# Pre-norm FFT attention with running sums, then a gated fp8-weight feed-forward

A Trainium2 kernel in Tile, and a series of changes to it. Each change is traced through the code, then its result is given.

The kernel handles 16 chunks of 128 rows in a software-pipelined loop: each chunk is normalised, transposed on the tensor engine and projected with weights into which `fold_in` has multiplied the forward transform. Vector, scalar and GpSimd instructions normalise each head's spectrum, triangular matmuls with a carried row form the running sum, and `project` with `finish` adds the attention result and stores it to `y_all`. Between these steps and during the first `ffn` call the feed-forward weights are rounded to fp8 values, and `ffn` runs per batch with activations split into high and low `F32R` parts. PSUM's eight banks are shared by tags "acc" (4), "b" (2) and "tp" (2). Tile derives the waits from the accesses, under `tc.manual_schedule()`, and a tag's slot is reused once the last reader of its earlier tile is done.

## The reference

~~~python
import numpy as np
import jax
import jax.numpy as jnp
def _softmax(x, axis=-1):
    return jax.nn.softmax(x, axis=axis)
def _gelu(x):
    return jax.nn.gelu(x, approximate=True)
def _silu(x):
    return jax.nn.silu(x)
def _sigmoid(x):
    return jax.nn.sigmoid(x)
def _layernorm(x, axis=-1, eps=1e-05):
    m = jnp.mean(x, axis=axis, keepdims=True)
    v = jnp.var(x, axis=axis, keepdims=True)
    return (x - m) / jnp.sqrt(v + eps)
def _scatter_add(tgt, idx, src, axis=0):
    return tgt.at[idx].add(src)
def _segment_sum(src, seg, n):
    return jax.ops.segment_sum(src, seg, n)
kernel_name = 'mk_seq_preln_d1_jaxref_r4_29c9e0'
def setup_inputs(seed: int=0):
    np.random.seed(seed)
    _w = jnp.asarray
    def _L0_attn_setup():
        import jax, jax.numpy as jnp
        import numpy as np
        NUM_HEADS = 16
        def _l2_normalize_complex(z):
            n = jnp.sqrt(jnp.sum(jnp.abs(z) ** 2, axis=-1, keepdims=True))
            return z / n
        key = jax.random.key(seed)
        k1, k2, k3, k4 = jax.random.split(key, 4)
        B, S, D = (4, 1024, 512)
        scale = 1.0 / np.sqrt(D)
        return {'x': jax.random.normal(k1, (B, S, D), dtype=jnp.float32), 'W_q': jax.random.normal(k2, (D, D), dtype=jnp.float32) * scale, 'W_kv': jax.random.normal(k3, (D, D), dtype=jnp.float32) * scale, 'W_o': jax.random.normal(k4, (D, D), dtype=jnp.float32) * scale}
    _L0_attn_in = _L0_attn_setup()
    def _L0_ffn_setup():
        import jax, jax.numpy as jnp
        import numpy as np
        B, S, H, I = (1, 64, 512, 1536)
        def _quantized_matmul(x, w, scale):
            wq = w.astype(jnp.float8_e4m3fn).astype(x.dtype)
            y = jnp.einsum('bsi,io->bso', x, wq)
            return y * scale
        key = jax.random.key(seed)
        ks = jax.random.split(key, 7)
        return {'x': jax.random.normal(ks[0], (B, S, H), dtype=jnp.float32), 'gate_w': jax.random.normal(ks[1], (H, I), dtype=jnp.float32) * 0.02, 'up_w': jax.random.normal(ks[2], (H, I), dtype=jnp.float32) * 0.02, 'down_w': jax.random.normal(ks[3], (I, H), dtype=jnp.float32) * 0.02, 'gate_scale': jax.random.uniform(ks[4], (I,), dtype=jnp.float32, minval=0.5, maxval=1.5), 'up_scale': jax.random.uniform(ks[5], (I,), dtype=jnp.float32, minval=0.5, maxval=1.5), 'down_scale': jax.random.uniform(ks[6], (H,), dtype=jnp.float32, minval=0.5, maxval=1.5)}
    _L0_ffn_in = _L0_ffn_setup()
    _d = {'L0_attn_x': _L0_attn_in['x'], 'L0_attn_W_q': _L0_attn_in['W_q'], 'L0_attn_W_kv': _L0_attn_in['W_kv'], 'L0_attn_W_o': _L0_attn_in['W_o'], 'L0_ffn_gate_w': _L0_ffn_in['gate_w'], 'L0_ffn_up_w': _L0_ffn_in['up_w'], 'L0_ffn_down_w': _L0_ffn_in['down_w'], 'L0_ffn_gate_scale': _L0_ffn_in['gate_scale'], 'L0_ffn_up_scale': _L0_ffn_in['up_scale'], 'L0_ffn_down_scale': _L0_ffn_in['down_scale']}
    _x0 = _d['L0_attn_x']
    _d['L0_attn_x'] = jax.random.normal(jax.random.fold_in(jax.random.key(seed), 1), (4, 512, 512), dtype=_x0.dtype)
    del _x0
    return _d
def reference(L0_attn_x, L0_attn_W_q, L0_attn_W_kv, L0_attn_W_o, L0_ffn_gate_w, L0_ffn_up_w, L0_ffn_down_w, L0_ffn_gate_scale, L0_ffn_up_scale, L0_ffn_down_scale):
    def _L0_attn_ref(x, W_q, W_kv, W_o):
        import jax, jax.numpy as jnp
        import numpy as np
        NUM_HEADS = 16
        def _l2_normalize_complex(z):
            n = jnp.sqrt(jnp.sum(jnp.abs(z) ** 2, axis=-1, keepdims=True))
            return z / n
        B, S, D = x.shape
        H = NUM_HEADS
        hd = D // H
        q = (x @ W_q.T).reshape(B, S, H, hd)
        kv = (x @ W_kv.T).reshape(B, S, H, hd)
        qf = jnp.fft.fft(q, axis=-1)
        kvf = jnp.fft.fft(kv, axis=-1)
        qf = _l2_normalize_complex(qf)
        kvf = _l2_normalize_complex(kvf)
        kvf = jnp.cumsum(kvf, axis=1)
        qv = qf * kvf
        values_hat = jnp.fft.ifft(qv, axis=-1).real.astype(x.dtype)
        values_hat = values_hat.reshape(B, S, D)
        return values_hat @ W_o.T
    def _L0_ffn_ref(x, gate_w, up_w, down_w, gate_scale, up_scale, down_scale):
        import jax, jax.numpy as jnp
        import numpy as np
        B, S, H, I = (1, 64, 512, 1536)
        def _quantized_matmul(x, w, scale):
            wq = w.astype(jnp.float8_e4m3fn).astype(x.dtype)
            y = jnp.einsum('bsi,io->bso', x, wq)
            return y * scale
        gate = jax.nn.silu(_quantized_matmul(x, gate_w, gate_scale))
        up = _quantized_matmul(x, up_w, up_scale)
        fuse = gate * up
        return _quantized_matmul(fuse, down_w, down_scale)
    x = L0_attn_x
    x = x + _L0_attn_ref(_layernorm(x, axis=-1), L0_attn_W_q, L0_attn_W_kv, L0_attn_W_o)
    x = x + _L0_ffn_ref(_layernorm(x, axis=-1), L0_ffn_gate_w, L0_ffn_up_w, L0_ffn_down_w, L0_ffn_gate_scale, L0_ffn_up_scale, L0_ffn_down_scale)
    return x
_drawn_inputs = setup_inputs
def setup_inputs(seed=0):
    import zlib
    import numpy as np
    out = dict(_drawn_inputs(seed))
    spreads = {}
    factors = {}
    for name, (base, spread) in spreads.items():
        noise = np.random.default_rng([zlib.crc32(name.encode()), seed]).standard_normal(out[name].shape)
        drawn = base * np.exp(spread * noise) if base else spread * noise
        out[name] = jnp.asarray(drawn.astype(out[name].dtype))
    for name, factor in factors.items():
        out[name] = (out[name] * factor).astype(out[name].dtype)
    return out
~~~

## The kernel

This version passes the check below.

~~~python
from contextlib import ExitStack
import concourse.bass as bass
import concourse.tile as tile
from concourse import mybir
from concourse._compat import with_exitstack
F32 = mybir.dt.float32
I32 = mybir.dt.int32
F32R = mybir.dt.float32r
AF = mybir.ActivationFunctionType
ALU = mybir.AluOpType
AX = mybir.AxisListType
PSUM = bass.MemoryType.PSUM
P = 128
HD = 32
HK = HD // 2
EPS = 1e-5
E4M3_MIN_NORMAL = 2.0**-6
E4M3_OVERFLOW = 464.0
ROUNDER = 1.5 * 2.0**20
DOWN = 2.0**-40
HUGE = 2.0**127
@with_exitstack
def tile_fft_attention_then_fp8_ffn(
    ctx: ExitStack,
    tc: tile.TileContext,
    x: bass.AP,
    w_q: bass.AP,
    w_kv: bass.AP,
    w_oT: bass.AP,
    gate_w: bass.AP,
    up_w: bass.AP,
    down_w: bass.AP,
    gate_scale: bass.AP,
    up_scale: bass.AP,
    down_scale: bass.AP,
    tables: bass.AP,
    out: bass.AP,
):
    nc = tc.nc
    B, S, D = x.shape
    FF = gate_w.shape[1]
    H = D // HD
    KC = D // P
    MC = FF // P
    TC = S // P
    NB = FF // S
    ctx.enter_context(tc.manual_schedule())
    const = ctx.enter_context(tc.tile_pool(name="const", bufs=1))
    big = ctx.enter_context(tc.tile_pool(name="big", bufs=6))
    work = ctx.enter_context(tc.tile_pool(name="work", bufs=2))
    ps = ctx.enter_context(tc.tile_pool(name="ps", bufs=2, space=PSUM))
    dram = ctx.enter_context(tc.tile_pool(name="dram", bufs=1, space=bass.MemoryType.DRAM))
    chunks = [(b, c) for b in range(B) for c in range(TC)]
    N = len(chunks)
    tab = const.tile([P, 4, P], F32, name="tab")
    nc.sync.dma_start(tab[:, :2, :], tables[:, :2, :])
    fwd, ident, inv, tri = (tab[:, i, :] for i in range(4))
    xt = {}
    def load_x(i):
        b, c = chunks[i]
        t = work.tile([P, D], F32, tag="x", name=f"x_{b}_{c}", bufs=6)
        nc.sync.dma_start(t, x[b, c * P : (c + 1) * P, :])
        xt[i] = t
    def big_tile(name, dtype=F32):
        return big.tile([P, KC, D], dtype, tag="big", name=name)
    raw = []
    for i, w in enumerate((w_q, w_kv, w_oT)):
        t = big_tile(f"raw{i}")
        for j in range(KC):
            nc.sync.dma_start(t[:, j, :], w[j * P : (j + 1) * P, :])
            if (i, j) == (0, 1):
                load_x(0)
        raw.append(t)
        if i == 0:
            load_x(1)
        elif i == 1:
            nc.sync.dma_start(tab[:, 2:, :], tables[:, 2:, :])
            load_x(2)
    gus = const.tile([P, 2, MC], F32, name="gus")
    dsc = const.tile([P, D], F32, name="dsc")
    nc.scalar.dma_start(gus[:, 0, :], gate_scale)
    nc.scalar.dma_start(gus[:, 1, :], up_scale)
    nc.scalar.dma_start(dsc, down_scale.partition_broadcast(P))
    over = const.tile([P, 1], F32, name="over")
    nc.gpsimd.memset(over, -E4M3_OVERFLOW * DOWN * HUGE)
    table = const.tile([P, 1], F32, name="table")
    nc.gpsimd.memset(table, 0.0)
    nc.scalar.activation(table, table, AF.Silu)
    nhalf = const.tile([P, H], F32, name="nhalf")
    nc.gpsimd.memset(nhalf, -0.5)
    tri_r = const.tile([P, P], F32R, name="tri_r")
    wg = const.tile([P, KC, FF], F32R, name="wg")
    wu = const.tile([P, KC, FF], F32R, name="wu")
    wd = const.tile([P, MC, D], F32R, name="wd")
    y_all = dram.tile([B, TC, P, D], F32, name="y_all")
    wq = big_tile("wq")
    wkv = big_tile("wkv")
    wo = big_tile("wo")
    def fold_in(w, r):
        pw = [ps.tile([P, D], F32, tag="acc", name=f"pw{i}", bufs=4) for i in range(KC)]
        for j in range(KC):
            for i in range(KC):
                nc.tensor.matmul(
                    pw[i][:, j * P : (j + 1) * P],
                    lhsT=r[:, j, i * P : (i + 1) * P],
                    rhs=fwd,
                    start=True,
                    stop=True,
                )
        for i in range(KC):
            (nc.scalar.copy, nc.vector.tensor_copy)[i % 2](w[:, i, :], pw[i])
    def fold_out(w, r):
        for j in range(KC):
            pw = ps.tile([P, D], F32, tag="acc", name="pw", bufs=4)
            nc.tensor.matmul(pw, lhsT=inv, rhs=r[:, j, :], start=True, stop=True)
            nc.scalar.copy(w[:, j, :], pw)
    U1 = 12
    QN = 1024
    QH = QN // D
    units = []
    for n in range(NB):
        for dst, src in ((wg, gate_w), (wu, up_w), (wd, down_w)):
            for k in range(0, KC, QH):
                if src is down_w:
                    to = dst[:, n * KC + k : n * KC + k + QH, :]
                else:
                    to = dst[:, k : k + QH, n * D : (n + 1) * D]
                units.append((to, src, n, k))
    staged = {}
    quant = {}
    def load_unit(u):
        _, src, n, k = units[u]
        if k == 0:
            t = big_tile("rawf")
            if src is down_w:
                rows = src[n * KC * P : (n + 1) * KC * P, :]
            else:
                rows = src[:, n * D : (n + 1) * D]
            nc.sync.dma_start(t, rows.rearrange("(k p) n -> p k n", p=P))
            staged[u] = staged[u + 1] = t
    def quant_abs(u):
        if u >= len(units):
            return
        k = units[u][3]
        w = staged[u][:, k : k + QH, :]
        a = work.tile([P, QH, D], F32, tag="qa", name=f"qa_{u}")
        nc.scalar.activation(a, w, AF.Abs, scale=DOWN)
        quant[u] = (w, a)
    def quant_step(u):
        if u not in quant:
            return
        w, a = quant[u]
        m = work.tile([P, QH, D], F32, tag="qm", name=f"qm_{u}", bufs=1)
        nc.vector.tensor_scalar(
            m.bitcast(I32), a.bitcast(I32), 0x7F800000, None, ALU.bitwise_and
        )
        if u < U1:
            nc.scalar.activation(a, a, AF.Identity, scale=HUGE, bias=over)
        else:
            nc.gpsimd.tensor_scalar(a, a, -E4M3_OVERFLOW * DOWN, HUGE, ALU.add, ALU.mult)
        quant[u] = (w, a, m)
    def quant_floor(u):
        if u in quant:
            _, a, m = quant[u]
            nc.vector.scalar_tensor_tensor(m, a, E4M3_MIN_NORMAL * DOWN, m, ALU.max, ALU.max)
    def quant_round(u, part=None):
        if u in quant:
            w, a, m = quant[u]
            if part != 1:
                nc.vector.scalar_tensor_tensor(a, m, ROUNDER / DOWN, w, ALU.mult, ALU.add)
            if part != 0:
                nc.vector.scalar_tensor_tensor(
                    units[u][0], m, -ROUNDER / DOWN, a, ALU.mult, ALU.add
                )
    def stats(src, name):
        st = work.tile([P, 6], F32, tag="st6", name=f"st_{name}", bufs=3)
        nc.vector.bn_stats(st, src)
        mv = work.tile([P, 2], F32, tag="mv", name=f"mv_{name}", bufs=5)
        nc.vector.bn_aggr(mv, st)
        rstd = work.tile([P, 1], F32, tag="rstd", name=f"rstd_{name}", bufs=5)
        nc.vector.tensor_scalar(rstd, mv[:, 1:2], EPS, None, ALU.add)
        nc.gpsimd.tensor_tensor(rstd, rstd, nhalf[:, 0:1], ALU.pow)
        return mv, rstd
    def normed(src, mv_rstd, name):
        mv, rstd = mv_rstd
        xn = work.tile([P, D], F32, tag="xn", name=f"xn_{name}", bufs=3)
        nc.vector.tensor_scalar(xn, src, mv[:, 0:1], rstd, ALU.subtract, ALU.mult)
        return xn
    def transpose(src, name):
        pt = ps.tile([P, KC, P], F32, tag="tp", name=f"pt_{name}")
        for k in range(KC):
            nc.tensor.transpose(pt[:, k, :], src[:, k * P : (k + 1) * P], ident)
        return pt
    def heads(t):
        return t.rearrange("p (h f) -> p h f", f=HD)
    st_x, xns, xnTs, pqs, sss, rns, qns, kns, carries, cums, qvs, qvTs, pos = (
        {} for _ in range(13)
    )
    def nm(i):
        return "%d_%d" % chunks[i]
    def x_stats(i):
        st_x[i] = stats(xt[i], f"a{nm(i)}")
    def x_norm(i):
        xns[i] = normed(xt[i], st_x.pop(i), f"a{nm(i)}")
    def x_transpose(i):
        pt = transpose(xns.pop(i), f"a{nm(i)}")
        xnTs[i] = work.tile([P, KC, P], F32, tag="T", name=f"xnT_{nm(i)}", bufs=3)
        nc.scalar.copy(xnTs[i], pt)
    def spectrum(i, j):
        if j == 1:
            pqs[i] = {}
        pq = ps.tile([P, D], F32, tag="acc", name=f"pq{j}_{nm(i)}", bufs=4)
        w = (wq, wkv)[j]
        for k in range(KC):
            nc.tensor.matmul(
                pq, lhsT=xnTs[i][:, k, :], rhs=w[:, k, :], start=k == 0, stop=k == KC - 1
            )
        pqs[i][j] = pq
    def squares(i, j):
        sq = work.tile([P, D], F32, tag="tmp", name=f"sq{j}_{nm(i)}")
        nc.scalar.activation(sq, pqs[i][j], AF.Square)
        ss = work.tile([P, H], F32, tag=f"ss{j}", name=f"ss{j}_{nm(i)}")
        nc.vector.tensor_reduce(ss, heads(sq), AX.X, ALU.add)
        sss[i, j] = ss
    def norms(i, j):
        rns[i, j] = work.tile([P, H], F32, tag=f"rn{j}", name=f"rn{j}_{nm(i)}")
        nc.gpsimd.tensor_tensor(rns[i, j], sss.pop((i, j)), nhalf, ALU.pow)
    def scaled(i, j, t):
        nc.vector.tensor_tensor(
            heads(t),
            heads(pqs[i][j]),
            rns[i, j].unsqueeze(2).to_broadcast([P, H, HD]),
            ALU.mult,
        )
    def k_scaled(i):
        kn = work.tile([P, D], F32, tag="kn", name=f"kn_{nm(i)}")
        scaled(i, 1, kn)
        if i in carries:
            row = carries.pop(i)
            nc.vector.tensor_tensor(kn[:1, :], kn[:1, :], row, ALU.add)
        kh = work.tile([P, D], F32R, tag="kh", name=f"kh_{nm(i)}", bufs=3)
        kl = work.tile([P, D], F32R, tag="kl", name=f"kl_{nm(i)}", bufs=3)
        nc.scalar.copy(kh, kn)
        kns[i] = (kn, kh, kl)
    def k_low(i):
        kn, kh, kl = kns[i]
        nc.vector.tensor_tensor(kl, kn, kh.bitcast(F32), ALU.subtract)
    def q_scaled(i):
        qns[i] = work.tile([P, D], F32, tag="qn", name=f"qn_{nm(i)}")
        scaled(i, 0, qns[i])
    def running(i):
        cum = ps.tile([P, D], F32, tag="b", name=f"cum_{nm(i)}")
        for n, v in enumerate(kns[i][1:]):
            nc.tensor.matmul(cum, lhsT=tri_r, rhs=v, start=n == 0, stop=n == 1)
        cums[i] = cum
    def carry(i):
        if chunks[i][1] + 1 < TC:
            end = work.tile([P, D], F32, tag="end", name=f"end_{nm(i)}")
            nc.scalar.copy(end[P - 32 :, :], cums[i][P - 32 :, :])
            row = work.tile([1, D], F32, tag="row", name=f"row_{nm(i)}")
            nc.scalar.dma_start(row, end[P - 1 :, :])
            carries[i + 1] = row
    def products(i):
        qn, cum = qns.pop(i), cums.pop(i)
        qv = work.tile([P, D], F32, tag="qv", name=f"qv_{nm(i)}")
        cross = work.tile([P, D], F32, tag="cross", name=f"cross_{nm(i)}", bufs=1)
        qh, ch, xh = heads(qn), heads(cum), heads(cross)
        nc.vector.tensor_tensor(qv, qn, cum, ALU.mult)
        nc.vector.tensor_tensor(xh[:, :, :HK], qh[:, :, :HK], ch[:, :, HK:], ALU.mult)
        nc.vector.tensor_tensor(xh[:, :, HK:], qh[:, :, HK:], ch[:, :, :HK], ALU.mult)
        qvs[i] = (qv, cross)
    def combined(i):
        qv, cross = qvs[i]
        vh, xh = heads(qv), heads(cross)
        nc.gpsimd.tensor_tensor(
            vh[:, :, 1:HK], vh[:, :, 1:HK], vh[:, :, HK + 1 :], ALU.subtract
        )
        nc.gpsimd.tensor_tensor(
            vh[:, :, HK + 1 :], xh[:, :, 1:HK], xh[:, :, HK + 1 :], ALU.add
        )
    def v_transpose(i):
        pt = transpose(qvs.pop(i)[0], f"v{nm(i)}")
        qvTs[i] = work.tile([P, KC, P], F32, tag="T", name=f"qvT_{nm(i)}", bufs=3)
        nc.scalar.copy(qvTs[i], pt)
    def project(i):
        po = ps.tile([P, D], F32, tag="b", name=f"po_{nm(i)}")
        qvT = qvTs.pop(i)
        for k in range(KC):
            nc.tensor.matmul(
                po, lhsT=qvT[:, k, :], rhs=wo[:, k, :], start=k == 0, stop=k == KC - 1
            )
        pos[i] = po
    def finish(i):
        b, c = chunks[i]
        y = xt.pop(i)
        nc.vector.tensor_tensor(y, pos.pop(i), y, ALU.add)
        nc.sync.dma_start(y_all[b, c], y)
    ys, yhs, yls, st_y = {}, {}, {}, {}
    def load_y(b):
        ys[b] = big_tile(f"ys_{b}")
        nc.sync.dma_start(ys[b], y_all[b].rearrange("c p d -> p c d"))
    def y_stats(b, c):
        st_y[b, c] = stats(ys[b][:, c, :], f"f{b}_{c}")
    def y_norm(b, c):
        if c == 0:
            yhs[b] = big_tile(f"yh_{b}", F32R)
            yls[b] = big_tile(f"yl_{b}", F32R)
        xns["y", b, c] = normed(ys[b][:, c, :], st_y.pop((b, c)), f"f{b}_{c}")
    def y_transpose(b, c):
        pt = transpose(xns.pop(("y", b, c)), f"f{b}_{c}")
        s = slice(c * P, (c + 1) * P)
        hi, lo = yhs[b][:, :, s], yls[b][:, :, s]
        nc.scalar.copy(hi, pt)
        nc.vector.tensor_tensor(lo, pt, hi.bitcast(F32), ALU.subtract)
    def ffn(b, on_pe, between, behind):
        yh, yl = yhs.pop(b), yls.pop(b)
        y = ys.pop(b)
        fused = {}
        pd = []
        for m in range(MC + 1):
            if m < MC:
                pgu = []
                for j, w in enumerate((wg, wu)):
                    p = ps.tile([P, S], F32, tag="b", name=f"gu{j}_{b}_{m}")
                    for k in range(KC):
                        for v in (yh, yl):
                            nc.tensor.matmul(
                                p,
                                lhsT=w[:, k, m * P : (m + 1) * P],
                                rhs=v[:, k, :],
                                start=k == 0 and v is yh,
                                stop=k == KC - 1 and v is yl,
                            )
                    pgu.append(p)
                    if j == 0:
                        on_pe(m, 0)
                g = work.tile([P, S], F32, tag="tmp", name=f"g_{b}_{m}")
                nc.scalar.activation(g, pgu[0], AF.Silu, scale=gus[:, 0, m : m + 1])
                f = work.tile([P, S], F32, tag="qn", name=f"f_{b}_{m}")
                nc.vector.scalar_tensor_tensor(
                    f, pgu[1], gus[:, 1, m : m + 1], g, ALU.mult, ALU.mult
                )
                fh = work.tile([P, S], F32R, tag="kh", name=f"fh_{b}_{m}", bufs=3)
                fl = work.tile([P, S], F32R, tag="kl", name=f"fl_{b}_{m}", bufs=3)
                nc.scalar.copy(fh, f)
                between(m)
                nc.vector.tensor_tensor(fl, f, fh.bitcast(F32), ALU.subtract)
                fused[m] = (fh, fl)
                on_pe(m, 1)
            last = b == B - 1
            if last and m == MC - 2:
                ready = []
            elif last and m == MC - 1:
                ready = [m - 2]
            elif last and m == MC:
                ready = [m - 2, m - 1]
            else:
                ready = [m - 1] if m > 0 else []
            for c in range(TC if ready else 0):
                if m == 1:
                    pd.append(ps.tile([P, D], F32, tag="acc", name=f"pd_{b}_{c}", bufs=4))
                for n in ready:
                    for v in fused[n]:
                        nc.tensor.matmul(
                            pd[c],
                            lhsT=v[:, c * P : (c + 1) * P],
                            rhs=wd[:, n, :],
                            start=n == 0 and v is fused[n][0],
                            stop=n == MC - 1 and v is fused[n][1],
                        )
            if m < MC:
                behind(m)
        for c in range(TC):
            o = work.tile([P, D], F32, tag="x", name=f"o_{b}_{c}", bufs=6)
            nc.vector.tensor_tensor(o, pd[c], dsc, ALU.mult)
            add = nc.vector if b == B - 1 and c % 2 else nc.gpsimd
            add.tensor_tensor(o, o, y[:, c, :], ALU.add)
            nc.sync.dma_start(out[b, c * P : (c + 1) * P, :], o)
    def pair(n):
        return range(2 * n, 2 * n + 2) if 0 <= n < TC // 2 else ()
    def at(f, i, *more):
        if 0 <= i < N:
            f(i, *more)
    x_stats(0)
    x_norm(0)
    fold_in(wq, raw[0])
    x_transpose(0)
    x_stats(1)
    x_norm(1)
    x_stats(2)
    fold_in(wkv, raw[1])
    nc.vector.tensor_copy(tri_r, tri)
    turn = [0] + list(range(2, U1 + 1))
    for i in range(N):
        u = turn.index(i) if i in turn else None
        at(spectrum, i, 1)
        if i == 0:
            load_unit(0)
            fold_out(wo, raw[2])
            squares(0, 1)
            quant_abs(0)
        if i == N - 6:
            load_y(0)
        at(finish, i - 3)
        at(load_x, i + 3)
        at(k_scaled, i - 1)
        if u:
            quant_step(u)
        at(k_low, i - 1)
        if i == 1:
            quant_floor(0)
            quant_round(0)
        at(x_norm, i + 2)
        if i > 0:
            squares(i, 1)
        at(norms, i, 1)
        at(x_transpose, i + 1)
        if i != 2:
            at(v_transpose, i - 2)
        for c in pair(i - (N - 4)):
            y_stats(0, c)
        at(q_scaled, i - 1)
        at(spectrum, i, 0)
        if i == 2:
            v_transpose(0)
        if u:
            quant_floor(u)
        squares(i, 0)
        for c in pair(i - (N - 2)):
            y_transpose(0, c)
        at(running, i - 1)
        at(carry, i - 1)
        for c in pair(i - (N - 3)):
            y_norm(0, c)
        at(products, i - 1)
        at(combined, i - 1)
        if u == 0:
            quant_step(0)
        norms(i, 0)
        at(x_stats, i + 3)
        if u:
            quant_round(u)
        if i + 1 in turn:
            u = turn.index(i + 1)
            load_unit(u)
            quant_abs(u)
        at(project, i - 2)
    for u in range(U1, len(units)):
        load_unit(u)
    finish(N - 3)
    k_scaled(N - 1)
    k_low(N - 1)
    q_scaled(N - 1)
    parts = []
    for u in range(U1, len(units)):
        parts += [(quant_step, u), (quant_floor, u), (quant_round, u, 0), (quant_round, u, 1)]
    def next_part():
        if parts:
            f, *of = parts.pop(0)
            if f is quant_step:
                quant_abs(of[0])
            f(*of)
    for b in range(B):
        def on_pe(m, part, b=b):
            if part == 0:
                if b == 0 and m < 2:
                    v_transpose(N - 2 + m)
                if b == 0 and m == 1:
                    finish(N - 2)
                return
            if b == 0 and m == 0:
                running(N - 1)
                products(N - 1)
                combined(N - 1)
                project(N - 2)
            if b + 1 < B and m >= MC - 2:
                for c in pair(m - (MC - 2)):
                    y_transpose(b + 1, c)
        def between(m, b=b):
            if b == 0 and m > 0:
                next_part()
        def behind(m, b=b):
            if b == 0:
                if m == 1:
                    project(N - 1)
                    finish(N - 1)
                for _ in range(2 if m > 0 else 1):
                    next_part()
            if b + 1 < B:
                if m == 4:
                    load_y(b + 1)
                for c in pair(m - (MC - 3)):
                    y_norm(b + 1, c)
                for c in pair(m - (MC - 4)):
                    y_stats(b + 1, c)
        ffn(b, on_pe, between, behind)
def _tables():
    import numpy as np
    n = np.arange(HD)[:, None]
    k = np.arange(1, HK)[None, :]
    a = 2.0 * np.pi * ((n * k) % HD) / HD
    one, alt = np.ones((HD, 1)), 1.0 - 2.0 * (n % 2)
    rt = 1.0 / np.sqrt(HD)
    fwd = np.concatenate([one * rt, np.cos(a) / 4, alt * rt, np.sin(a) / 4], axis=1)
    inv = np.concatenate([one, np.cos(a), alt, np.sin(a)], axis=1) / HD
    t = np.zeros((P, 4, P), np.float32)
    t[:, 0] = np.kron(np.eye(P // HD), fwd)
    t[:, 1] = np.eye(P)
    t[:, 2] = np.kron(np.eye(P // HD), inv)
    t[:, 3] = np.triu(np.ones((P, P)))
    return t
def kernel(**inputs):
    import numpy as np
    import concourse.bacc as bacc
    from concourse.bass_utils import run_bass_kernel_spmd
    def chunked(v):
        return np.ascontiguousarray(np.asarray(v).reshape(-1, P).T)
    given = {k: np.asarray(v) for k, v in inputs.items()}
    sent = {
        "x": given["L0_attn_x"],
        "w_q": given["L0_attn_W_q"],
        "w_kv": given["L0_attn_W_kv"],
        "w_oT": given["L0_attn_W_o"].T,
        "gate_w": given["L0_ffn_gate_w"],
        "up_w": given["L0_ffn_up_w"],
        "down_w": given["L0_ffn_down_w"],
        "gate_scale": chunked(given["L0_ffn_gate_scale"]),
        "up_scale": chunked(given["L0_ffn_up_scale"]),
        "down_scale": given["L0_ffn_down_scale"],
        "tables": _tables(),
    }
    nc = bacc.Bacc("TRN2", target_bir_lowering=False, num_devices=1)
    arrays, args = {}, []
    for name, a in sent.items():
        a = np.ascontiguousarray(a)
        arrays[f"in_{name}"] = a
        args.append(
            nc.dram_tensor(f"in_{name}", a.shape, mybir.dt.from_np(a.dtype), kind="ExternalInput").ap()
        )
    args.append(nc.dram_tensor("out_0", given["L0_attn_x"].shape, F32, kind="ExternalOutput").ap())
    with tile.TileContext(nc) as tc:
        tile_fft_attention_then_fp8_ffn(tc, *args)
    r = run_bass_kernel_spmd(nc, [arrays], core_ids=[0])
    return r.results[0]["out_0"]
~~~

## The check

Each version is built for the chip and then run in the instruction-level simulator with its race detector on. The run must end, and the outputs must be finite and agree with the reference within bounds. A version can fail by a data race (a PSUM bank conflict among them), a semaphore race, a deadlock, NaN or inf, wrong values, a read of memory that it has not written, or a refusal by the build. The simulator fills memory that was never written with NaN and refuses most reads of bytes that still belong to an earlier tile. Tile gives a tile its slot at its first write; tiles of one tag take their slots in the order in which the code first writes them, while other ready work may be reordered; a deadlock over slots is found when the kernel is built.

## Change 1, to the kernel above

~~~diff
--- before.py
+++ after.py
@@ -24,6 +24,7 @@
     ctx: ExitStack,
     tc: tile.TileContext,
     x: bass.AP,
+    xT: bass.AP,
     w_q: bass.AP,
     w_kv: bass.AP,
     w_oT: bass.AP,
@@ -55,7 +56,10 @@
     tab = const.tile([P, 4, P], F32, name="tab")
     nc.sync.dma_start(tab[:, :2, :], tables[:, :2, :])
     fwd, ident, inv, tri = (tab[:, i, :] for i in range(4))
-    xt = {}
+    xt, xTs = {}, {}
+    def load_xT(i):
+        xTs[i] = work.tile([P, KC, P], F32, tag="xT", name=f"xT_{i}", bufs=4)
+        nc.sync.dma_start(xTs[i], xT[i])
     def load_x(i):
         b, c = chunks[i]
         t = work.tile([P, D], F32, tag="x", name=f"x_{b}_{c}", bufs=6)
@@ -64,18 +68,18 @@
     def big_tile(name, dtype=F32):
         return big.tile([P, KC, D], dtype, tag="big", name=name)
     raw = []
-    for i, w in enumerate((w_q, w_kv, w_oT)):
+    for i, w in enumerate((w_kv, w_q, w_oT)):
         t = big_tile(f"raw{i}")
         for j in range(KC):
             nc.sync.dma_start(t[:, j, :], w[j * P : (j + 1) * P, :])
-            if (i, j) == (0, 1):
-                load_x(0)
+            if (i, j) == (0, 0):
+                nc.sync.dma_start(tab, tables)
         raw.append(t)
-        if i == 0:
-            load_x(1)
-        elif i == 1:
-            nc.sync.dma_start(tab[:, 2:, :], tables[:, 2:, :])
-            load_x(2)
+        if i < 2:
+            load_xT(i)
+            load_x(i)
+    load_xT(2)
+    load_x(2)
     gus = const.tile([P, 2, MC], F32, name="gus")
     dsc = const.tile([P, D], F32, name="dsc")
     nc.scalar.dma_start(gus[:, 0, :], gate_scale)
@@ -93,9 +97,16 @@
     wu = const.tile([P, KC, FF], F32R, name="wu")
     wd = const.tile([P, MC, D], F32R, name="wd")
     y_all = dram.tile([B, TC, P, D], F32, name="y_all")
+    wkv = big_tile("wkv")
     wq = big_tile("wq")
-    wkv = big_tile("wkv")
     wo = big_tile("wo")
+    def centered(r, j):
+        t = r[:, j, :]
+        st = work.tile([P, 6], F32, tag="st6", name=f"st_w{j}", bufs=3)
+        nc.vector.bn_stats(st, t)
+        mv = work.tile([P, 2], F32, tag="mv", name=f"mv_w{j}", bufs=5)
+        nc.vector.bn_aggr(mv, st)
+        nc.vector.tensor_scalar(t, t, mv[:, 0:1], None, ALU.subtract)
     def fold_in(w, r):
         pw = [ps.tile([P, D], F32, tag="acc", name=f"pw{i}", bufs=4) for i in range(KC)]
         for j in range(KC):
@@ -193,19 +204,13 @@
         return pt
     def heads(t):
         return t.rearrange("p (h f) -> p h f", f=HD)
-    st_x, xns, xnTs, pqs, sss, rns, qns, kns, carries, cums, qvs, qvTs, pos = (
-        {} for _ in range(13)
+    st_x, xns, pqs, sss, rns, qns, kns, carries, cums, qvs, qvTs, pos = (
+        {} for _ in range(12)
     )
     def nm(i):
         return "%d_%d" % chunks[i]
     def x_stats(i):
         st_x[i] = stats(xt[i], f"a{nm(i)}")
-    def x_norm(i):
-        xns[i] = normed(xt[i], st_x.pop(i), f"a{nm(i)}")
-    def x_transpose(i):
-        pt = transpose(xns.pop(i), f"a{nm(i)}")
-        xnTs[i] = work.tile([P, KC, P], F32, tag="T", name=f"xnT_{nm(i)}", bufs=3)
-        nc.scalar.copy(xnTs[i], pt)
     def spectrum(i, j):
         if j == 1:
             pqs[i] = {}
@@ -213,12 +218,12 @@
         w = (wq, wkv)[j]
         for k in range(KC):
             nc.tensor.matmul(
-                pq, lhsT=xnTs[i][:, k, :], rhs=w[:, k, :], start=k == 0, stop=k == KC - 1
+                pq, lhsT=xTs[i][:, k, :], rhs=w[:, k, :], start=k == 0, stop=k == KC - 1
             )
         pqs[i][j] = pq
     def squares(i, j):
         sq = work.tile([P, D], F32, tag="tmp", name=f"sq{j}_{nm(i)}")
-        nc.scalar.activation(sq, pqs[i][j], AF.Square)
+        nc.scalar.activation(sq, pqs[i][j], AF.Square, scale=st_x[i][1])
         ss = work.tile([P, H], F32, tag=f"ss{j}", name=f"ss{j}_{nm(i)}")
         nc.vector.tensor_reduce(ss, heads(sq), AX.X, ALU.add)
         sss[i, j] = ss
@@ -226,10 +231,12 @@
         rns[i, j] = work.tile([P, H], F32, tag=f"rn{j}", name=f"rn{j}_{nm(i)}")
         nc.gpsimd.tensor_tensor(rns[i, j], sss.pop((i, j)), nhalf, ALU.pow)
     def scaled(i, j, t):
-        nc.vector.tensor_tensor(
+        nc.vector.scalar_tensor_tensor(
             heads(t),
             heads(pqs[i][j]),
+            st_x[i][1],
             rns[i, j].unsqueeze(2).to_broadcast([P, H, HD]),
+            ALU.mult,
             ALU.mult,
         )
     def k_scaled(i):
@@ -280,7 +287,7 @@
         )
     def v_transpose(i):
         pt = transpose(qvs.pop(i)[0], f"v{nm(i)}")
-        qvTs[i] = work.tile([P, KC, P], F32, tag="T", name=f"qvT_{nm(i)}", bufs=3)
+        qvTs[i] = work.tile([P, KC, P], F32, tag="qvT", name=f"qvT_{nm(i)}")
         nc.scalar.copy(qvTs[i], pt)
     def project(i):
         po = ps.tile([P, D], F32, tag="b", name=f"po_{nm(i)}")
@@ -381,14 +388,14 @@
     def at(f, i, *more):
         if 0 <= i < N:
             f(i, *more)
+    for j in range(KC):
+        centered(raw[0], j)
+    fold_in(wkv, raw[0])
     x_stats(0)
-    x_norm(0)
-    fold_in(wq, raw[0])
-    x_transpose(0)
+    for j in range(KC):
+        centered(raw[1], j)
     x_stats(1)
-    x_norm(1)
     x_stats(2)
-    fold_in(wkv, raw[1])
     nc.vector.tensor_copy(tri_r, tri)
     turn = [0] + list(range(2, U1 + 1))
     for i in range(N):
@@ -396,12 +403,13 @@
         at(spectrum, i, 1)
         if i == 0:
             load_unit(0)
-            fold_out(wo, raw[2])
             squares(0, 1)
+            fold_in(wq, raw[1])
             quant_abs(0)
         if i == N - 6:
             load_y(0)
         at(finish, i - 3)
+        at(load_xT, i + 3)
         at(load_x, i + 3)
         at(k_scaled, i - 1)
         if u:
@@ -410,17 +418,17 @@
         if i == 1:
             quant_floor(0)
             quant_round(0)
-        at(x_norm, i + 2)
         if i > 0:
             squares(i, 1)
         at(norms, i, 1)
-        at(x_transpose, i + 1)
         if i != 2:
             at(v_transpose, i - 2)
         for c in pair(i - (N - 4)):
             y_stats(0, c)
         at(q_scaled, i - 1)
         at(spectrum, i, 0)
+        if i == 0:
+            fold_out(wo, raw[2])
         if i == 2:
             v_transpose(0)
         if u:
@@ -513,11 +521,14 @@
     import numpy as np
     import concourse.bacc as bacc
     from concourse.bass_utils import run_bass_kernel_spmd
+    def turned(v):
+        return np.asarray(v).reshape(-1, P, v.shape[-1] // P, P).transpose(0, 3, 2, 1)
     def chunked(v):
         return np.ascontiguousarray(np.asarray(v).reshape(-1, P).T)
     given = {k: np.asarray(v) for k, v in inputs.items()}
     sent = {
         "x": given["L0_attn_x"],
+        "xT": turned(given["L0_attn_x"]),
         "w_q": given["L0_attn_W_q"],
         "w_kv": given["L0_attn_W_kv"],
         "w_oT": given["L0_attn_W_o"].T,
~~~

The change loads a host-transposed `xT`, centres `w_q` and `w_kv` on chip, applies `rstd` after the projections, and moves `fold_in(wq, ...)` into the first loop pass. Two things are to be checked: whether the four `pw` tiles of `fold_in` can get "acc" slots while `pq1_0_0` is live, and whether five `rstd` slots cover every `st_x` entry still to be read when `y_stats` allocates.

Tag "acc" has `bufs=4`. In pass 0 `at(spectrum, i, 1)` writes `pq1_0_0`, whose last reader is `k_scaled(0)` in pass 1. `fold_in(wq, raw[1])` stands between them and writes `pw[0]` to `pw[3]` at j = 0, so three `pw` tiles take the free slots and `pw3` needs a fifth.

No holder can leave. `pw0` to `pw2` are copied out after their j = 3 matmuls, which the code places behind the j = 0 matmul into `pw3` under `tc.manual_schedule()`. `pq1_0_0` waits for `k_scaled(0)`, a vector instruction behind the `nc.vector.tensor_copy` of `pw[3]`, and that copy needs the waiting matmul. `spectrum(0, 0)` is stuck behind too, so `xT_0` stays held and `load_xT(4)` finds four "xT" slots taken.

Tag "rstd" holds a second fault. In pass 12, before `q_scaled(11)`, chunks 11 to 14 hold four slots, `y_stats(0, 0)` takes the fifth and `y_stats(0, 1)` needs a sixth. The "acc" circle stands in pass 0 and is met first.

Verdict: it deadlocks.

Result: the version deadlocked.

~~~text
DeadlockException: Deadlock detected!
Tile pw3_221 (needed by I-225, InstMatmult from kernel.py::114) is waiting for a slot of tag 'acc' of pool 'ps' (bufs=4); all of that tag's slots are held by pq1_0_0_207, pw0_218, pw1_219, pw2_220.
Tile xT_4_288 (needed by I-289, InstDMACopy from kernel.py::62) is waiting for a slot of tag 'xT' of pool 'work' (bufs=4); all of that tag's slots are held by xT_0_79, xT_1_88, xT_2_97, xT_3_244.
If the tiles on a line above must be live at the same time, raise bufs= for their tag or give some of them another tag.
  line 552, in kernel: with tile.TileContext(nc) as tc:
~~~

## Change 2, to the kernel above

~~~diff
--- before.py
+++ after.py
@@ -24,6 +24,7 @@
     ctx: ExitStack,
     tc: tile.TileContext,
     x: bass.AP,
+    xT: bass.AP,
     w_q: bass.AP,
     w_kv: bass.AP,
     w_oT: bass.AP,
@@ -55,7 +56,10 @@
     tab = const.tile([P, 4, P], F32, name="tab")
     nc.sync.dma_start(tab[:, :2, :], tables[:, :2, :])
     fwd, ident, inv, tri = (tab[:, i, :] for i in range(4))
-    xt = {}
+    xt, xTs = {}, {}
+    def load_xT(i):
+        xTs[i] = work.tile([P, KC, P], F32, tag="xT", name=f"xT_{i}", bufs=4)
+        nc.sync.dma_start(xTs[i], xT[i])
     def load_x(i):
         b, c = chunks[i]
         t = work.tile([P, D], F32, tag="x", name=f"x_{b}_{c}", bufs=6)
@@ -64,18 +68,18 @@
     def big_tile(name, dtype=F32):
         return big.tile([P, KC, D], dtype, tag="big", name=name)
     raw = []
-    for i, w in enumerate((w_q, w_kv, w_oT)):
+    for i, w in enumerate((w_kv, w_q, w_oT)):
         t = big_tile(f"raw{i}")
         for j in range(KC):
             nc.sync.dma_start(t[:, j, :], w[j * P : (j + 1) * P, :])
-            if (i, j) == (0, 1):
-                load_x(0)
+            if (i, j) == (0, 0):
+                nc.sync.dma_start(tab, tables)
         raw.append(t)
-        if i == 0:
-            load_x(1)
-        elif i == 1:
-            nc.sync.dma_start(tab[:, 2:, :], tables[:, 2:, :])
-            load_x(2)
+        if i < 2:
+            load_xT(i)
+            load_x(i)
+    load_xT(2)
+    load_x(2)
     gus = const.tile([P, 2, MC], F32, name="gus")
     dsc = const.tile([P, D], F32, name="dsc")
     nc.scalar.dma_start(gus[:, 0, :], gate_scale)
@@ -93,11 +97,19 @@
     wu = const.tile([P, KC, FF], F32R, name="wu")
     wd = const.tile([P, MC, D], F32R, name="wd")
     y_all = dram.tile([B, TC, P, D], F32, name="y_all")
+    wkv = big_tile("wkv")
     wq = big_tile("wq")
-    wkv = big_tile("wkv")
     wo = big_tile("wo")
+    def centered(r, j):
+        t = r[:, j, :]
+        st = work.tile([P, 6], F32, tag="st6", name=f"st_w{j}", bufs=3)
+        nc.vector.bn_stats(st, t)
+        mv = work.tile([P, 2], F32, tag="mv", name=f"mv_w{j}", bufs=8)
+        nc.vector.bn_aggr(mv, st)
+        nc.vector.tensor_scalar(t, t, mv[:, 0:1], None, ALU.subtract)
     def fold_in(w, r):
-        pw = [ps.tile([P, D], F32, tag="acc", name=f"pw{i}", bufs=4) for i in range(KC)]
+        pw = [ps.tile([P, D], F32, tag="acc", name=f"pw{i}", bufs=4) for i in range(KC - 1)]
+        pw.append(ps.tile([P, D], F32, tag="b", name=f"pw{KC - 1}"))
         for j in range(KC):
             for i in range(KC):
                 nc.tensor.matmul(
@@ -175,9 +187,9 @@
     def stats(src, name):
         st = work.tile([P, 6], F32, tag="st6", name=f"st_{name}", bufs=3)
         nc.vector.bn_stats(st, src)
-        mv = work.tile([P, 2], F32, tag="mv", name=f"mv_{name}", bufs=5)
+        mv = work.tile([P, 2], F32, tag="mv", name=f"mv_{name}", bufs=8)
         nc.vector.bn_aggr(mv, st)
-        rstd = work.tile([P, 1], F32, tag="rstd", name=f"rstd_{name}", bufs=5)
+        rstd = work.tile([P, 1], F32, tag="rstd", name=f"rstd_{name}", bufs=8)
         nc.vector.tensor_scalar(rstd, mv[:, 1:2], EPS, None, ALU.add)
         nc.gpsimd.tensor_tensor(rstd, rstd, nhalf[:, 0:1], ALU.pow)
         return mv, rstd
@@ -213,12 +225,12 @@
         w = (wq, wkv)[j]
         for k in range(KC):
             nc.tensor.matmul(
-                pq, lhsT=xnTs[i][:, k, :], rhs=w[:, k, :], start=k == 0, stop=k == KC - 1
+                pq, lhsT=xTs[i][:, k, :], rhs=w[:, k, :], start=k == 0, stop=k == KC - 1
             )
         pqs[i][j] = pq
     def squares(i, j):
         sq = work.tile([P, D], F32, tag="tmp", name=f"sq{j}_{nm(i)}")
-        nc.scalar.activation(sq, pqs[i][j], AF.Square)
+        nc.scalar.activation(sq, pqs[i][j], AF.Square, scale=st_x[i][1])
         ss = work.tile([P, H], F32, tag=f"ss{j}", name=f"ss{j}_{nm(i)}")
         nc.vector.tensor_reduce(ss, heads(sq), AX.X, ALU.add)
         sss[i, j] = ss
@@ -226,10 +238,12 @@
         rns[i, j] = work.tile([P, H], F32, tag=f"rn{j}", name=f"rn{j}_{nm(i)}")
         nc.gpsimd.tensor_tensor(rns[i, j], sss.pop((i, j)), nhalf, ALU.pow)
     def scaled(i, j, t):
-        nc.vector.tensor_tensor(
+        nc.vector.scalar_tensor_tensor(
             heads(t),
             heads(pqs[i][j]),
+            st_x[i][1],
             rns[i, j].unsqueeze(2).to_broadcast([P, H, HD]),
+            ALU.mult,
             ALU.mult,
         )
     def k_scaled(i):
@@ -280,7 +294,7 @@
         )
     def v_transpose(i):
         pt = transpose(qvs.pop(i)[0], f"v{nm(i)}")
-        qvTs[i] = work.tile([P, KC, P], F32, tag="T", name=f"qvT_{nm(i)}", bufs=3)
+        qvTs[i] = work.tile([P, KC, P], F32, tag="qvT", name=f"qvT_{nm(i)}")
         nc.scalar.copy(qvTs[i], pt)
     def project(i):
         po = ps.tile([P, D], F32, tag="b", name=f"po_{nm(i)}")
@@ -381,14 +395,14 @@
     def at(f, i, *more):
         if 0 <= i < N:
             f(i, *more)
+    for j in range(KC):
+        centered(raw[0], j)
+    fold_in(wkv, raw[0])
     x_stats(0)
-    x_norm(0)
-    fold_in(wq, raw[0])
-    x_transpose(0)
+    for j in range(KC):
+        centered(raw[1], j)
     x_stats(1)
-    x_norm(1)
     x_stats(2)
-    fold_in(wkv, raw[1])
     nc.vector.tensor_copy(tri_r, tri)
     turn = [0] + list(range(2, U1 + 1))
     for i in range(N):
@@ -396,12 +410,13 @@
         at(spectrum, i, 1)
         if i == 0:
             load_unit(0)
-            fold_out(wo, raw[2])
             squares(0, 1)
+            fold_in(wq, raw[1])
             quant_abs(0)
         if i == N - 6:
             load_y(0)
         at(finish, i - 3)
+        at(load_xT, i + 3)
         at(load_x, i + 3)
         at(k_scaled, i - 1)
         if u:
@@ -410,17 +425,17 @@
         if i == 1:
             quant_floor(0)
             quant_round(0)
-        at(x_norm, i + 2)
         if i > 0:
             squares(i, 1)
         at(norms, i, 1)
-        at(x_transpose, i + 1)
         if i != 2:
             at(v_transpose, i - 2)
         for c in pair(i - (N - 4)):
             y_stats(0, c)
         at(q_scaled, i - 1)
         at(spectrum, i, 0)
+        if i == 0:
+            fold_out(wo, raw[2])
         if i == 2:
             v_transpose(0)
         if u:
@@ -513,11 +528,14 @@
     import numpy as np
     import concourse.bacc as bacc
     from concourse.bass_utils import run_bass_kernel_spmd
+    def turned(v):
+        return np.asarray(v).reshape(-1, P, v.shape[-1] // P, P).transpose(0, 3, 2, 1)
     def chunked(v):
         return np.ascontiguousarray(np.asarray(v).reshape(-1, P).T)
     given = {k: np.asarray(v) for k, v in inputs.items()}
     sent = {
         "x": given["L0_attn_x"],
+        "xT": turned(given["L0_attn_x"]),
         "w_q": given["L0_attn_W_q"],
         "w_kv": given["L0_attn_W_kv"],
         "w_oT": given["L0_attn_W_o"].T,
~~~

The change feeds projections from a host-transposed `xT`, centres the weights on chip, defers `rstd`, folds `wq` inside the loop with one `pw` in tag "b", and gives `mv` and `rstd` eight slots. Two things are to be checked: whether eight `rstd` slots cover all pending readers when `y_stats` allocates, and whether `fold_in` and `fold_out` get their PSUM slots while `pq` tiles are live.

A chunk's `rstd` is now last read by `q_scaled(i)` in pass i + 1, and `x_stats(i + 3)` comes late in pass i, so four chunk tiles are pending between passes. In pass 12 `y_stats` adds two before `q_scaled(11)`: six. After that release and `x_stats(15)` six remain. In pass 13 `y_stats` adds two more before `q_scaled(12)`: chunks 12 to 15 and four `f0` tiles, exactly eight. `q_scaled(12)` and `y_norm` then release three.

In pass 0 `pq1_0_0` holds one "acc" slot. `fold_in(wq, raw[1])` takes the other three, and its fourth tile goes to "b", where `cum` first appears in pass 1. The copies release all four. With `pq0_0_0` live as well, `fold_out` cycles four tiles through two slots, each freed by its own `nc.scalar.copy`.

The values hold because subtracting each weight row's mean removes x's mean from the product, and `rstd` is one factor per row, applied in `squares` and `scaled`.

Verdict: it passes the check.

Result: the version passed the check.

## Change 3, on top of change 2

~~~diff
--- before.py
+++ after.py
@@ -104,7 +104,7 @@
         t = r[:, j, :]
         st = work.tile([P, 6], F32, tag="st6", name=f"st_w{j}", bufs=3)
         nc.vector.bn_stats(st, t)
-        mv = work.tile([P, 2], F32, tag="mv", name=f"mv_w{j}", bufs=8)
+        mv = work.tile([P, 2], F32, tag="mv", name=f"mv_w{j}", bufs=5)
         nc.vector.bn_aggr(mv, st)
         nc.vector.tensor_scalar(t, t, mv[:, 0:1], None, ALU.subtract)
     def fold_in(w, r):
@@ -187,9 +187,9 @@
     def stats(src, name):
         st = work.tile([P, 6], F32, tag="st6", name=f"st_{name}", bufs=3)
         nc.vector.bn_stats(st, src)
-        mv = work.tile([P, 2], F32, tag="mv", name=f"mv_{name}", bufs=8)
+        mv = work.tile([P, 2], F32, tag="mv", name=f"mv_{name}", bufs=5)
         nc.vector.bn_aggr(mv, st)
-        rstd = work.tile([P, 1], F32, tag="rstd", name=f"rstd_{name}", bufs=8)
+        rstd = work.tile([P, 1], F32, tag="rstd", name=f"rstd_{name}", bufs=5)
         nc.vector.tensor_scalar(rstd, mv[:, 1:2], EPS, None, ALU.add)
         nc.gpsimd.tensor_tensor(rstd, rstd, nhalf[:, 0:1], ALU.pow)
         return mv, rstd
@@ -205,19 +205,13 @@
         return pt
     def heads(t):
         return t.rearrange("p (h f) -> p h f", f=HD)
-    st_x, xns, xnTs, pqs, sss, rns, qns, kns, carries, cums, qvs, qvTs, pos = (
-        {} for _ in range(13)
+    st_x, xns, pqs, sss, rns, qns, kns, carries, cums, qvs, qvTs, pos = (
+        {} for _ in range(12)
     )
     def nm(i):
         return "%d_%d" % chunks[i]
     def x_stats(i):
         st_x[i] = stats(xt[i], f"a{nm(i)}")
-    def x_norm(i):
-        xns[i] = normed(xt[i], st_x.pop(i), f"a{nm(i)}")
-    def x_transpose(i):
-        pt = transpose(xns.pop(i), f"a{nm(i)}")
-        xnTs[i] = work.tile([P, KC, P], F32, tag="T", name=f"xnT_{nm(i)}", bufs=3)
-        nc.scalar.copy(xnTs[i], pt)
     def spectrum(i, j):
         if j == 1:
             pqs[i] = {}
~~~

The change returns the `mv` tiles of `centered` and `stats` and the `rstd` tile of `stats` to `bufs=5`, and removes `x_norm`, `x_transpose` and `xnTs`. Two things are to be checked: whether five `rstd` slots suffice for the chunks awaiting `q_scaled` plus the tiles `y_stats` writes before it, and whether five `mv` slots are released in time for `centered` and `stats`.

A chunk's `rstd` is read by `squares`, by `k_scaled` and last by `q_scaled(i)` in pass i + 1. `x_stats(i + 3)` comes late in pass i. When pass 12 begins, chunks 11, 12, 13 and 14 therefore hold four of the five "rstd" slots. `y_stats(0, 0)` and `y_stats(0, 1)` stand in that pass ahead of `at(q_scaled, i - 1)`. The first takes the fifth slot, and the second needs a sixth for its `nc.vector.tensor_scalar(rstd, ...)`.

Each release stands behind that instruction on the vector engine. Chunk 11 leaves at `q_scaled(11)`, later in pass 12. Chunks 12 to 14 leave at `q_scaled` in passes 13 to 15, and the tile of `y_stats(0, 0)` leaves at `y_norm(0, 0)` in pass 13. The write waits for a slot, and the readers that would free one wait behind the write.

Tag "mv" has room. `centered` and `x_stats` tiles are last read by the next vector `tensor_scalar`, and `y_stats` keeps at most four for `y_norm`. The circle over "rstd" is what stops the kernel.

Verdict: it deadlocks.

Result: the version deadlocked.

~~~text
DeadlockException: Deadlock detected!
Tile rstd_f0_1_1168 (needed by I-1169, InstTensorScalarPtr from kernel.py::193) is waiting for a slot of tag 'rstd' of pool 'work' (bufs=5); all of that tag's slots are held by rstd_a2_3_872, rstd_a3_0_951, rstd_a3_1_1031, rstd_a3_2_1111, rstd_f0_0_1161.
If the tiles on a line above must be live at the same time, raise bufs= for their tag or give some of them another tag.
  line 553, in kernel: with tile.TileContext(nc) as tc:
~~~

## Change 4, to the kernel above

~~~diff
--- before.py
+++ after.py
@@ -152,7 +152,7 @@
         w, a = quant[u]
         m = work.tile([P, QH, D], F32, tag="qm", name=f"qm_{u}", bufs=1)
         nc.vector.tensor_scalar(
-            m.bitcast(I32), a.bitcast(I32), 0x7F800000, None, ALU.bitwise_and
+            m.bitcast(I32), a.bitcast(I32), 0x7F800000, 0x0CC00000, ALU.bitwise_and, ALU.max
         )
         if u < U1:
             nc.scalar.activation(a, a, AF.Identity, scale=HUGE, bias=over)
~~~

The change adds a second operation to the `tensor_scalar` that writes `m` in `quant_step`, taking the maximum with `0x0CC00000` after the exponent mask. Two things are to be checked: whether `ALU.bitwise_and` and `ALU.max` may share one instruction on these `I32` views, and whether `m` after `quant_floor` still holds the power of two that `quant_round` needs for every weight.

The `tensor_scalar` in `quant_step` now has `ALU.bitwise_and` as its first operation and `ALU.max` as its second, over `I32` views of `a` and `m`. The Trainium skill's page "DVE: scalar operands, raw-bit mode, write accounting and state across instructions" says that AND works in a bit-vector mode, in which stream elements and scalars pass as raw bits. The skill's page "VectorE: DVE Perf Modes" gives fp32 as the internal compute, with integer operands converted to it. `ALU.max` is an arithmetic operation of that second kind. One instruction cannot pass its stream raw for the mask and converted for the maximum, so the pair has no legal form. The first such instruction is traced by `quant_step(0)`, late in pass 0.

The value of `m` decides nothing. `0x0CC00000` has exponent field 25 and reads as 1.5 · 2^-102. `quant_floor` already raises `m` to at least `E4M3_MIN_NORMAL * DOWN`, which is 2^-46, so the power of two would be unchanged. The mixed pair of operations is refused when `quant_step(0)` builds it.

Verdict: the build refuses it.

Result: the version was refused by the build.

~~~text
AssertionError: tensor_scalar: op0=bitwise_and and op1=max pair a bitwise op with an arithmetic op; both must be bitwise or both arithmetic (bypass pairs with either)
  line 542, in kernel: tile_fft_attention_then_fp8_ffn(tc, *args)
  line 438, in tile_fft_attention_then_fp8_ffn: quant_step(0)
  line 154, in quant_step: nc.vector.tensor_scalar(
~~~

## Change 5, to the kernel above

~~~diff
--- before.py
+++ after.py
@@ -93,11 +93,19 @@
     wu = const.tile([P, KC, FF], F32R, name="wu")
     wd = const.tile([P, MC, D], F32R, name="wd")
     y_all = dram.tile([B, TC, P, D], F32, name="y_all")
+    wkv = big_tile("wkv")
     wq = big_tile("wq")
-    wkv = big_tile("wkv")
     wo = big_tile("wo")
+    def centered(r, j):
+        t = r[:, j, :]
+        st = work.tile([P, 6], F32, tag="st6", name=f"st_w{j}", bufs=3)
+        nc.vector.bn_stats(st, t)
+        mv = work.tile([P, 2], F32, tag="mv", name=f"mv_w{j}", bufs=5)
+        nc.vector.bn_aggr(mv, st)
+        nc.vector.tensor_scalar(t, t, mv[:, 0:1], None, ALU.subtract)
     def fold_in(w, r):
-        pw = [ps.tile([P, D], F32, tag="acc", name=f"pw{i}", bufs=4) for i in range(KC)]
+        pw = [ps.tile([P, D], F32, tag="acc", name=f"pw{i}", bufs=4) for i in range(KC - 1)]
+        pw.append(ps.tile([P, D], F32, tag="b", name=f"pw{KC - 1}"))
         for j in range(KC):
             for i in range(KC):
                 nc.tensor.matmul(
@@ -175,9 +183,9 @@
     def stats(src, name):
         st = work.tile([P, 6], F32, tag="st6", name=f"st_{name}", bufs=3)
         nc.vector.bn_stats(st, src)
-        mv = work.tile([P, 2], F32, tag="mv", name=f"mv_{name}", bufs=5)
+        mv = work.tile([P, 2], F32, tag="mv", name=f"mv_{name}", bufs=8)
         nc.vector.bn_aggr(mv, st)
-        rstd = work.tile([P, 1], F32, tag="rstd", name=f"rstd_{name}", bufs=5)
+        rstd = work.tile([P, 1], F32, tag="rstd", name=f"rstd_{name}", bufs=8)
         nc.vector.tensor_scalar(rstd, mv[:, 1:2], EPS, None, ALU.add)
         nc.gpsimd.tensor_tensor(rstd, rstd, nhalf[:, 0:1], ALU.pow)
         return mv, rstd
~~~

The change defines `centered`, takes the last `pw` of `fold_in` from tag "b", reorders the `wkv` and `wq` tile calls, and raises `mv` and `rstd` in `stats` to eight slots. Two things are to be checked: whether every "mv" tile allocated during the build agrees on its slot count, and whether `fold_in` gets and releases its "b" slot without blocking later users.

`stats` states `bufs=8` for "mv" and `centered` states `bufs=5`. The prologue calls `x_stats`, `x_norm`, `fold_in` and `x_transpose`, and no line calls `centered`. Its tile is never requested, so every "mv" tile in the build comes from `stats` with the same count. "rstd" also has one allocating line. Three more slots in each tag cost 192 bytes per partition at 32 bytes each.

`fold_in` runs twice before the loop. Each call writes three "acc" tiles of four slots and one "b" tile of two, each one bank of 2 KiB. The four j matmuls of a tile write separate columns with `start=True, stop=True`, so nothing accumulates across them. `pw[3]` is last read by `nc.vector.tensor_copy`, which needs only those matmuls and the `w` slot. The next "b" tile is `cum_0_0` in pass 1, and its turn comes after both copies.

The order of the `wkv` and `wq` tile calls gives no slot. `fold_in(wq, raw[0])` still makes its first write ahead of `fold_in(wkv, raw[1])`, and each call receives its own tile.

Verdict: it passes the check.

Result: the version passed the check.
